# A change to a kernel

A Trainium2 kernel in raw Bass. Each change is traced through the code before it is run; then its result is given, and at the end why.

## The inputs

From the reference program:

~~~python
kernel_name = 'mk_recurrent_d1_jaxref_r8_f52d35'
~~~

The reference program's inputs, by name, type and shape:

~~~text
L0_attn_hidden_states: float32 [2, 1024, 512]
L0_attn_in_proj_w: float32 [512, 2048]
L0_attn_conv_w: float32 [1024, 4]
L0_attn_conv_b: float32 [1024]
L0_attn_x_proj_w: float32 [64, 1024]
L0_attn_dt_proj_w: float32 [1024, 32]
L0_attn_dt_bias: float32 [1024]
L0_attn_A_log: float32 [1024, 16]
L0_attn_D_param: float32 [1024]
L0_attn_out_proj_w: float32 [512, 1024]
L0_attn_dt_ln_w: float32 [32]
L0_attn_B_ln_w: float32 [16]
L0_attn_C_ln_w: float32 [16]
L0_ffn_gate_q: int32 [1376, 512]
L0_ffn_gate_scale: float32 [1376]
L0_ffn_gate_A: float32 [512, 32]
L0_ffn_gate_B: float32 [32, 1376]
L0_ffn_up_q: int32 [1376, 512]
L0_ffn_up_scale: float32 [1376]
L0_ffn_up_A: float32 [512, 32]
L0_ffn_up_B: float32 [32, 1376]
L0_ffn_down_q: int32 [512, 1376]
L0_ffn_down_scale: float32 [512]
L0_ffn_down_A: float32 [1376, 32]
L0_ffn_down_B: float32 [32, 512]
~~~

## The kernel

This version passes the check below. Parts that the changes do not touch are left out, as marked.

~~~python
from contextlib import ExitStack
import numpy as np
import concourse.bass as bass
from concourse import mybir
F32 = mybir.dt.float32
I32 = mybir.dt.int32
ALU = mybir.AluOpType
ACT = mybir.ActivationFunctionType
AX = mybir.AxisListType
P = 128
NB, L, H = 2, 1024, 512
D, NS, R, KC = 1024, 16, 32, 4
E = R + 2 * NS
I = 1376
IT = 11
IM = 126
HK, DB, TB = H // P, D // P, L // P
HALVES, DH = 2, DB // 2
CH = L // HALVES
JD = CH // P
LN_EPS, RMS_EPS = 1e-5, 1e-6
Q_ZERO, Q_STEP, LR_SCALE = 7.5, 0.005, 0.02
CW, CB, DTB, DP, AL = 0, KC, KC + 1, KC + 2, KC + 3
NCC = AL + NS
W_HALF = IT + DH
W_USES = DB + HALVES * W_HALF
FILL = 3
LATE = IT - FILL
STEPS = [("z", i, s) for i in range(DH) for s in range(2 * HK)] + [("d", j, s) for j in range(CH // P)
                                                                  for s in range(IT)]
QUARTERS = 4 * (NS - LATE)
def steps_of(p):
    return STEPS[len(STEPS) * p // QUARTERS:len(STEPS) * (p + 1) // QUARTERS]
def ends(p):
    done = []
    for kind, i, s in steps_of(p):
        if kind == "z" and s % HK == HK - 1:
            done.append(("z", i, s // HK))
# ... lines 39 to 48 stand in the diff
YG = 3
YD = TB - YA
Y_ORDER = [2, 0, 3, 4, 5, 1, 6, 7]
Y_POS = [Y_ORDER.index(tb) for tb in range(TB)]
TD_HALF = (NS - 1) * YD + TB
TC_HALF = (NS - 1) * YA
SCRATCH = 2048
LR_USES = 3 * IT
QD = 3
def prepared(m):
    return range(IT * m // (DB - 1), IT * (m + 1) // (DB - 1)) if m + 1 < DB else range(0)
A_USES = DB
M_HALF = 2 * IT + 2 * DH + JD
TH_HALF = DH + JD // 2
M_USES = HALVES * M_HALF + TB
def build(nc, x, w_in, chan, w_x, w_dt, ln_w, w_out, gu_q, gu_s, dn_q, dn_s, lr_a, lr_b, out):
    ctx = ExitStack()
    with ctx:
        def sb(name, shape, dt=F32):
            return ctx.enter_context(nc.sbuf_tensor(name, shape, dt))
        def sem(name):
            return ctx.enter_context(nc.semaphore(name))
        w_gu = nc.dram_tensor("w_gu_scratch", [IT, P, 2 * HK * IM], F32).ap()
        ss_rows = nc.dram_tensor("ss_rows_scratch", [NB, E, L], F32).ap()
        z_rows = nc.dram_tensor("z_scratch", [NB, DB, P, L], F32).ap()
        g_rows = nc.dram_tensor("g_scratch", [NB, L, H], F32).ap()
        xnT = sb("xnT", [P, HK, L])
        xc = sb("xc", [P, DB, L])
        dt = sb("dt", [P, DH, L])
        dtx = sb("dtx", [P, DH, L])
        yT = sb("yT", [P, TB, DH * P])
        hb = sb("hb", [P, 2 * DH, L])
        ub = sb("ub", [P, 2, L])
        bn = sb("bn", [P, 2, L])
        yc = sb("yc", [P, 3, YG, DH * P])
        hid = sb("hid", [P, IT, CH])
        w_dn = sb("w_dn", [P, IT, H])
        w_ts = sb("w_ts", [P, 2, 2 * HK * IM])
        th = sb("th", [P, 2, CH])
        ident = sb("ident", [P, P])
        cc = sb("cc", [P, DB, NCC])
        lnw = sb("lnw", [P, E])
        st = sb("st", [P, TB, 6])
        mv = sb("mv", [P, TB, 2])
        rs = sb("rs", [P, TB])
        nm = sb("nm", [P, TB])
        ssm = sb("ssm", [P, TB, E])
# ... lines 96 to 103 stand in the diff
        xt = hid[:, 0:TB, :]
        gt = dtx[:, :, :].rearrange("p i (s c) -> p (i s) c", c=H)
        hid_flat = hid[:, :, :].rearrange("p a c -> p (a c)")
        dt_flat = dt[:, :, :].rearrange("p a c -> p (a c)")
        dtx_flat = dtx[:, :, :].rearrange("p a c -> p (a c)")
        WT = 2 * HK * IM
        wf = hid_flat[:, 0:QD * WT].rearrange("p (t c) -> p t c", t=QD)
        qs = [a[:, t, 0:WT].bitcast(I32) for a in (ub, bn) for t in range(2)]
        la = hid_flat[0:3 * R, QD * WT:QD * WT + IT * IM]
        lb = dtx_flat[0:3 * R, 0:IT * IM]
        scales = dt_flat[:, 0:2 * IT * IM + H]
        w_is = w_ts[:, :, 0:HK * P].rearrange("p t (k j) -> p t k j", k=HK)
# ... lines 116 to 123 stand in the diff
        s_past = sem("s_past")
        s_const = sem("s_const")
        s_fc = sem("s_fc")
        s_ident = sem("s_ident")
        s_negA = sem("s_negA")
        s_prep = sem("s_prep")
        s_q = [sem(f"s_q{t}") for t in range(QD)]
        s_scl = sem("s_scl")
        s_lr = sem("s_lr")
        s_deq = sem("s_deq")
# ... lines 134 to 142 left out
        s_tact = sem("s_T_act")
# ... lines 144 to 155 left out
        s_wx = sem("s_wx")
        s_wdt = sem("s_wdt")
        s_xp = sem("s_xp")
        s_xr = sem("s_xr")
        s_xt = sem("s_xt")
        s_xpr = sem("s_xpr")
        s_sq = sem("s_sq")
        s_ms = sem("s_ms")
        s_rms = sem("s_rms")
        s_rinv = sem("s_rinv")
# ... lines 166 to 171 stand in the diff
        s_e = sem("s_e")
        s_e1 = sem("s_e1")
        s_ln = sem("s_ln")
        s_nd = sem("s_nd")
        s_rl = sem("s_rl")
        s_dt = sem("s_dt")
        s_dtx = sem("s_dtx")
        s_B = [sem("s_B0"), sem("s_B1")]
        s_u = sem("s_u")
        s_a = sem("s_a")
# ... lines 182 to 196 left out
        CREDITS = {
            "vector": [(s_af, 2), (s_mf, 2), (s_deq, QD), (s_lrr, 3), (s_xc, 2), (s_scan, 2),
                       (s_y, 1), (s_ybr, 1)],
            "scalar": [(s_tact, 2)] + [(s, 16) for s in s_wst],
# ... lines 201 to 206 left out
        def t_group(b, h, n, tb):
            return b * T_DVE + h * (NS * TB) + n * TB + tb
        def summed(b, h, n, tb):
            at = n * YD + tb if n < NS - 1 else (NS - 1) * YD + Y_POS[tb]
            return (b * HALVES + h) * TD_HALF + at
        def by_dve(n, tb):
            return n == NS - 1 or tb < YD
        def ring(n, e):
            return (2 * n + e) % 3
        def copied(b, h, n, tb):
            return (b * HALVES + h) * TC_HALF + n * YA + tb - YD
        def gathered(b, h, n):
            return 16 * ((b * HALVES + h) * (NS - 2) + n)
# ... lines 220 to 223 left out
        def landed(b, off):
            return b * (8 * W_USES) + 16 * (off // 2 + 1)
        def w_half(h, n):
            return DB + h * W_HALF + n
        def m_half(b, h, j):
            return b * M_USES + h * M_HALF + j
        def unit(b, h, n, i):
            return b * (HALVES * NS * DH) + h * NS * DH + n * DH + i
        def fg_use(b, h, n):
            return b * (HALVES * W_HALF) + h * W_HALF + n
        def m_late(b, h, kind, i, c):
            return m_half(b, h, 2 * IT + (2 * i + c if kind == "z" else 2 * DH + i))
        def th_done(b, h, kind, i, c):
            return (b * HALVES + h) * (IT + 2 * DH + JD) + IT + (2 * i + c if kind == "z" else 2 * DH + i) + 1
        def th_stored(b, h, n):
            return 16 * ((b * HALVES + h) * TH_HALF + n + 2)
        def soft_tmp(i):
            return dtx[:, i, :], [ub[:, 0, :], ub[:, 1, :], hb[:, DH, :], hb[:, DH + 3, :]][i]
        def log_tile(i):
            return psA[:, i, :] if i < 2 else soft_tmp(i)[1]
        def blk(b, h, i):
            return b * DB + h * DH + i
        def lr_bank(part):
            return psM[:, 1, :] if part == 0 else psT[:, part - 1, :]
        def b_loads(b, h, pair):
            return b * (16 * HALVES * NS // 2) + (16 * (h * NS // 2 + 1)) + pair * 16
        def give_credits(engine, name):
            for s, n in CREDITS[name]:
                engine.sem_inc(s, n)
        def after_wait(engine):
            engine.sem_inc(s_past, 1)
        block = ctx.enter_context(nc.Block())
        @block.sync
        def _(sp):
            give_credits(sp, "sync")
            def load_x(b):
# ... lines 260 to 266 stand in the diff
            def load_q(turn):
                t = turn % QD
                sp.wait_ge(s_deq, turn + 1)
                if turn % 2 == 0:
                    sp.dma_start(qs[t], gu_q[turn // 2]).then_inc(s_q[t], 16)
                else:
                    sp.dma_start(qs[t][0:IM, 0:H], dn_q[turn // 2]).then_inc(s_q[t], 16)
            load_x(0)
            sp.dma_start(cc[:, :, :], chan).then_inc(s_const, 16)
            sp.dma_start(lnw[:, :], ln_w.to_broadcast([P, E])).then_inc(s_const, 16)
            load_w_in(0, 0)
            sp.dma_start(scales[:, 0:2 * IT * IM], gu_s.to_broadcast([P, 2 * IT * IM])).then_inc(s_fc, 16)
            sp.dma_start(scales[:, 2 * IT * IM:], dn_s.to_broadcast([P, H])).then_inc(s_fc, 16)
# ... lines 280 to 286 left out
            for b in range(NB):
                for m in range(DB):
                    if m + 2 < DB:
                        load_w_in(b, m + 2)
                    if b == 0:
                        for j in prepared(m):
                            for turn in range(2 * j + QD, min(2 * j + QD + 2, 2 * IT)):
                                load_q(turn)
                def load_g(n, off, t):
                    sp.wait_ge(s_wp, w_use(b, off) + 1)
                    sp.dma_start(w_ts[:, t, :], w_gu[n]).then_inc(s_w[t], 16)
                if b == 0:
                    for t in range(QD):
# ... lines 300 to 308 stand in the diff
                        sp.wait_ge(s_u, unit(b, h, n, 0) + 4)
                        sp.dma_start(bn[:, t, :], ss_rows[b, bass.ds(n + R, 1), :].to_broadcast([P, L])).then_inc(s_B[t], 16)
                    def load_z(i):
                        off = w_half(h, IT + i)
                        sp.wait_ge(s_wp, w_use(b, off) + 1)
                        sp.dma_start(w_is[:, off % 2, :, :], w_in[DB + h * DH + i]).then_inc(s_w[off % 2], 16)
                    def store(kind, i, c):
                        t = c if kind == "z" else i % 2
                        sp.wait_ge(s_mf, m_late(b, h, kind, i, c) + 3)
                        if kind == "z":
                            place = z_rows[b, h * DH + i, :, c * CH:(c + 1) * CH]
# ... lines 320 to 331 stand in the diff
                        elif what[0] == "Z":
                            load_z(what[1])
                        elif what[0] == "G":
                            if h + 1 < HALVES:
                                load_g(what[1], w_half(h + 1, what[1]), w_half(h + 1, what[1]) % 2)
                        elif what[0] == "back":
                            sp.wait_ge(s_tfd, t_group(b, h, NS - 1, 0))
                            for t in range(2):
                                sp.wait_ge(s_ths[t], th_stored(b, h, DH - 1))
                            for i in range(DH):
                                sp.dma_start(hb[:, i, :], z_rows[b, h * DH + i]).then_inc(s_zl, 16)
# ... lines 343 to 350 stand in the diff
                                sp.dma_start(w_o, w_out).then_inc(s_wo, 16)
                        else:
                            store(*what)
                sp.wait_ge(s_u, unit(b, HALVES, 0, 0) + 8)
                for t in range(2):
                    sp.wait_ge(s_ths[t], th_stored(b, HALVES - 1, TH_HALF - 1))
                sp.dma_start(gt, g_rows[b].rearrange("(a p) h -> p a h", p=P)).then_inc(s_gl, 16)
                sp.wait_ge(s_fd, b * TB + TB)
                sp.dma_start(xt, x[b].rearrange("(a p) h -> p a h", p=P)).then_inc(s_xg, 16)
                if b + 1 < NB:
                    sp.wait_ge(s_tfd, t_group(b, HALVES, 0, 0))
                    load_small()
                    sp.wait_ge(s_yb, blk(b, HALVES, 0))
# ... lines 364 to 371 left out
        def _(pool):
            give_credits(pool, "gpsimd")
            pool.memset(ident[:, :], 0.0).then_inc(s_ident, 1)
            pool.wait_ge(s_ident, 1)
            pool.affine_select(out=ident[:, :], in_=ident[:, :], compare_op=ALU.not_equal, fill=1.0,
                               base=0, pattern=[[-1, P]], channel_multiplier=1).then_inc(s_ident, 1)
            def layer_norm(b):
                pool.wait_ge(s_nm, b + 1)
                after_wait(pool)
                for tb in range(TB):
                    pool.tensor_scalar(yT[:, tb, :], yT[:, tb, :], rs[:, tb:tb + 1], nm[:, tb:tb + 1],
                                       ALU.mult, ALU.add).then_inc(s_xn, 1)
            layer_norm(0)
            for b in range(NB):
                for h in range(HALVES):
                    def input(n, t, i):
                        pool.wait_ge(s_scan, unit(b, h, n, i) + 1)
                        pool.tensor_tensor(ub[:, i % 2, :], dtx[:, i, :], bn[:, t, :], ALU.mult).then_inc(s_u, 1)
                    pool.wait_ge(s_B[0], b_loads(b, h, 0))
                    for i in range(DH):
                        pool.wait_ge(s_dtx, blk(b, h, i) + 1)
                        input(0, 0, i)
                    def gather_y(n, e):
                        pool.wait_ge(s_tcp, copied(b, h, n, YD + e * YG + YG))
                        pool.wait_ge(s_yacc[e], gathered(b, h, n - 1))
                        pool.dma_start(yT[:, YD + e * YG:YD + e * YG + YG, :].rearrange("p a c -> p (a c)"),
                                       yc[:, ring(n, e), :, :].rearrange("p a c -> p (a c)"),
                                       accum_op=ALU.add).then_inc(s_yacc[e], 16)
                    for n in range(1, NS):
# ... lines 401 to 407 left out
                    gather_y(NS - 2, 1)
                pool.wait_ge(s_xg, 16 * b + 16)
                after_wait(pool)
                def add_x(tb):
                    pool.wait_ge(s_mf, m_half(b, HALVES, 0) + tb + 3)
                    pool.tensor_tensor(xt[:, tb, :], xt[:, tb, :], gt[:, tb, :], ALU.add).then_inc(s_o, 1)
# ... lines 414 to 418 left out
        def _(act):
            give_credits(act, "scalar")
            def layer_norm(b):
                act.wait_ge(s_mv, b * TB + TB)
                act.activation(rs[:, :], mv[:, :, 1], ACT.Sqrt, bias=LN_EPS).then_inc(s_std, 1)
                for tb in range(TB):
                    act.wait_ge(s_tfa, t_use(b, tb) + 1)
                    act.activation(xnT[:, :, tb * P:(tb + 1) * P],
                                   psT[:, tb % 2, :].rearrange("p (k t) -> p k t", k=HK),
                                   ACT.Copy).then_inc(s_tact, 1)
            act.wait_ge(s_const, 32)
            act.activation(negA, negA, ACT.Exp).then_inc(s_negA, 1)
            layer_norm(0)
            for b in range(NB):
                def start_conv(m):
                    act.wait_ge(s_wp, w_use(b, m) + 3)
                    act.wait_ge(s_xc, b * DB + m + 1)
                    act.activation(tmp[:, m % 2, :], psA[:, m % 2, :], ACT.Identity,
                                   bias=hc[:, m, KC:KC + 1], scale=hc[:, m, KC - 1:KC]).then_inc(s_acc, 1)
                act.wait_ge(s_prep, 1)
                act.wait_ge(s_y, b * DB + 1)
                start_conv(0)
                for m in range(DB):
                    act.wait_ge(s_af, a_use(b, m) + 3)
                    act.activation(xc[:, m, :], tmp[:, m % 2, :], ACT.Silu).then_inc(s_xc, 1)
                    if m + 1 < DB:
                        start_conv(m + 1)
                    if b == 0:
# ... lines 447 to 464 stand in the diff
                        e, w = soft_tmp(i)
                        v = psA[:, i % 2, :]
                        bias = cc[:, h * DH + i, DTB:DTB + 1]
                        act.wait_ge(s_dtp, k + 1)
# ... lines 469 to 475 stand in the diff
                        act.wait_ge(s_abs, k + 1)
                        act.activation(e, e, ACT.Exp, scale=-1.0).then_inc(s_e, 1)
                        act.wait_ge(s_e, k + 1)
                        if h and i == 2:
                            act.wait_ge(s_tfd, t_group(b, h, 0, 0))
                        act.activation(w, e, ACT.Identity, bias=1.0).then_inc(s_e1, 1)
                    def log(h, i):
                        k = blk(b, h, i)
                        act.wait_ge(s_e1, k + 1)
                        act.wait_ge(s_nd, k + 1)
                        act.activation(log_tile(i), soft_tmp(i)[1], ACT.Ln).then_inc(s_ln, 1)
                    def decay(n, i):
                        act.wait_ge(s_scan, unit(b, h, n, i) + 1)
                        act.activation(psA[:, i % 2, :], dt[:, i, :], ACT.Exp,
                                       scale=negA[:, h * DH + i, bass.ds(n, 1)]).then_inc(s_a, 1)
                    def tanh_gate(n, t):
                        act.wait_ge(s_fg, fg_use(b, h, n) + 1)
                        act.activation(th[0:IM, t, :], psM[0:IM, 0, :], ACT.Tanh, scale=0.5).then_inc(s_th, 1)
                    def scale_y(n, tb):
                        act.wait_ge(s_tfd, t_group(b, h, n, Y_POS[tb]) + 1)
                        if n == 0:
                            if h:
                                act.wait_ge(s_yb, blk(b, h, 0))
# ... lines 499 to 504 left out
                        act.activation(to, psT[:, Y_POS[tb] % 2, :], ACT.Copy,
                                       scale=ssm[:, tb, R + NS + n:R + NS + n + 1]).then_inc(s_tcp, 1)
                    def ahead(n):
                        tanh_gate(n, n % 2)
                    def tanh_late(kind, i, c):
                        t = c if kind == "z" else i % 2
                        if kind == "d":
                            act.wait_ge(s_fd, b * TB + h * JD + i + 1)
                        elif c == 0:
                            act.wait_ge(s_fg, fg_use(b, h, IT + i) + 1)
                        else:
                            act.wait_ge(s_wp, w_use(b, w_half(h, IT + i)) + 3)
                        if kind == "z" and i == 0:
                            n = IT - 1 - (IT - 1 - c) % 2
                            act.wait_ge(s_mf, m_half(b, h, 2 * n + 1) + 3)
                        else:
                            act.wait_ge(s_ths[t], th_stored(b, h, (i if kind == "z" else DH + i // 2) - 1))
                        act.activation(th[:, t, :], psM[:, t, :], ACT.Tanh, scale=0.5).then_inc(s_th, 1)
                    for t in range(2):
                        act.wait_ge(s_ths[t], th_stored(b, h, -1))
                    if h == 0:
                        ahead(0)
                        for i in range(DH):
# ... lines 528 to 534 stand in the diff
                        log(h, i)
                    if h:
                        ahead(0)
                    for i in range(DH):
                        act.wait_ge(s_dt, blk(b, h, i) + 1)
                        decay(0, i)
                        if i == 1:
                            ahead(2 - h)
                    if h:
                        ahead(2)
# ... lines 545 to 553 left out
                    for p in range(QUARTERS):
# ... lines 555 to 562 left out
                        if h + 1 < HALVES and LATE + p // 4 == NS - 1:
                            if p % 4 > 1:
                                one_plus_exp(h + 1, p % 4 - 2)
                            relu_abs(h + 1, p % 4)
# ... lines 567 to 571 left out
        def _(pe):
            give_credits(pe, "tensor")
            def layer_norm(b, tb):
                pe.wait_ge(s_xn, b * TB + tb + 1)
                pe.wait_ge(s_tact, t_use(b, tb) + 1)
                for k in range(HK):
                    mm = pe.transpose(psT[:, tb % 2, k * P:(k + 1) * P], yT[:, tb, k * P:(k + 1) * P], ident[:, :])
                mm.then_inc(s_tfa, 1)
            def in_proj(t, dst):
                for c in range(2):
                    for k in range(HK):
                        mm = pe.matmul(psA[:, dst, c * 512:(c + 1) * 512], w_is[:, t, k, :],
                                       xnT[:, k, c * 512:(c + 1) * 512], start=(k == 0), stop=(k == HK - 1))
                return mm
            def low_rank(j):
                pe.wait_ge(s_lrr, 3 * j + 3)
                at = slice(j * IM, (j + 1) * IM)
                for k in range(HK):
                    for gu in range(2):
                        rows = slice(gu * R, (gu + 1) * R)
                        mm = pe.matmul(lr_bank(gu)[:, k * IM:(k + 1) * IM], la[rows, k * P:(k + 1) * P],
                                       lb[rows, at], start=True, stop=True)
                        if k == HK - 1:
                            mm.then_inc(s_lr, 1)
                rows = slice(2 * R, 3 * R)
                pe.matmul(lr_bank(2)[0:IM, :], la[rows, at], lb[rows, 0:H], start=True, stop=True).then_inc(s_lr, 1)
            def gate_up(b, h, n, t, q, land):
                gu = q // 2
                if q == 0:
                    pe.wait_ge(s_w[t], land)
                if q % 2 == 0:
                    pe.wait_ge(s_mf, m_half(b, h, 2 * n + gu) + 1)
                for k in range(2 * (q % 2), 2 * (q % 2) + 2):
                    at = (gu * HK + k) * IM
                    mm = pe.matmul(psM[0:IM, gu, :], w_ts[:, t, at:at + IM],
                                   xnT[:, k, h * CH:(h + 1) * CH], start=(k == 0), stop=(k == HK - 1))
                if q % 2 == 1:
                    mm.then_inc(s_fg if gu == 0 else s_wp, 1)
# ... lines 610 to 612 left out
            for b in range(NB):
                pe.wait_ge(s_tact, t_use(b, TB) + 2)
                def x_part(m):
                    pe.wait_ge(s_w[m % 2], landed(b, m))
                    pe.wait_ge(s_af, a_use(b, m) + 1)
                    in_proj(m % 2, m % 2).then_inc(s_wp, 1)
                def x_proj(k):
                    pe.wait_ge(s_xc, b * DB + k + 3)
                    for c in range(2):
                        mm = pe.matmul(psM[c * E:(c + 1) * E, 0, :], wx[:, k, :], xc[:, k, c * CH:(c + 1) * CH],
                                       start=(k == 0), stop=(k == DB - 1))
                    return mm
# ... lines 625 to 636 left out
                            if j + 1 < IT:
                                low_rank(j + 1)
                    if m > 0:
                        x_proj(m - 1)
                x_proj(DB - 1).then_inc(s_xp, 1)
                if b == 0:
                    pe.wait_ge(s_lrr, LR_USES + 3)
                pe.wait_ge(s_xr, b + 1)
                for a in range(JD):
                    mm = pe.transpose(psT[:, 0, a * P:(a + 1) * P], xr[:, a * P:(a + 1) * P], ident[:, :])
# ... lines 647 to 675 stand in the diff
                        pe.wait_ge(s_ybr, blk(b, h - 1, i) + 1)
                        for tb in range(TB):
                            mm = pe.transpose(psT[:, tb // 4, tb % 4 * P:(tb % 4 + 1) * P],
                                              yT[:, tb, i * P:(i + 1) * P], ident[:, :])
                        mm.then_inc(s_yb, 1)
                    def turn(n, t, tb):
                        at = Y_POS[tb]
                        if at == 0:
                            pe.wait_ge(s_scan, unit(b, h, n, DH) + 2)
                            if h:
                                pe.wait_ge(s_ybr, blk(b, h, 0) + 1)
# ... lines 687 to 692 left out
                        for i in range(DH):
                            mm = pe.transpose(psT[:, at % 2, i * P:(i + 1) * P],
                                              hb[:, t * DH + i, tb * P:(tb + 1) * P], ident[:, :])
                        mm.then_inc(s_tfd, 1)
                    def z_part(i, step):
                        off = w_half(h, IT + i)
                        c, k = divmod(step, HK)
                        if step == 0:
                            pe.wait_ge(s_w[off % 2], landed(b, off))
                        if k == 0:
                            pe.wait_ge(s_mf, m_late(b, h, "z", i, c) + 1)
                        mm = pe.matmul(psM[:, c, :], w_is[:, off % 2, k, :], xnT[:, k, c * 512:(c + 1) * 512],
                                       start=(k == 0), stop=(k == HK - 1))
                        if k == HK - 1:
                            mm.then_inc(s_fg if c == 0 else s_wp, 1)
                    def down(j, k):
# ... lines 709 to 711 left out
                            pe.wait_ge(s_mf, m_half(b, h, 2 * IT - 1) + 3)
                        mm = pe.matmul(psM[:, j % 2, :], hid[0:IM, k, j * P:(j + 1) * P], w_dn[0:IM, k, :],
                                       start=(k == 0), stop=(k == IT - 1))
                        if k == IT - 1:
                            mm.then_inc(s_fd, 1)
                    if h == HALVES:
                        break
                    def ahead(n):
                        for q in range(4):
                            gate_up(b, h, n, w_half(h, n) % 2, q, landed(b, w_half(h, n)))
# ... lines 722 to 730 stand in the diff
                            gate_up(b, h, 0, w_half(h, 0) % 2, i, landed(b, w_half(h, 0)))
                    for n in range(1, FILL):
                        ahead(n)
                    for n in range(LATE):
                        for q in range(4):
                            turn(n, n % 2, Y_ORDER[2 * q])
                            turn(n, n % 2, Y_ORDER[2 * q + 1])
                            gate_up(b, h, n + FILL, w_half(h, n + FILL) % 2, q, landed(b, w_half(h, n + FILL)))
                    for p in range(QUARTERS):
                        n, q = LATE + p // 4, p % 4
                        if h + 1 < HALVES and n == NS - 1:
# ... lines 742 to 749 left out
                def out_part(tb, ks):
                    if ks[0] == 0:
                        pe.wait_ge(s_mf, m_half(b, HALVES, 0) + tb + 1)
                    for k in ks:
                        if tb == 0:
                            pe.wait_ge(s_y, b * DB + k + 2)
                        mm = pe.matmul(psM[:, tb % 2, :], xc[:, k, tb * P:(tb + 1) * P], w_o[:, k, :],
                                       start=(k == 0), stop=(k == DB - 1))
                    if ks[-1] == DB - 1:
                        mm.then_inc(s_sp, 1)
# ... lines 760 to 765 left out
                if b + 1 < NB:
                    pe.wait_ge(s_ybr, blk(b, HALVES, 0) + 1)
# ... lines 768 to 773 left out
        def _(dve):
# ... lines 775 to 777 left out
            psT_row = psT[:, :, :].rearrange("p a c -> p (a c)")
            def statistics(b):
# ... lines 780 to 782 left out
                for tb in range(TB):
                    dve.wait_ge(s_st, b * TB + tb + 1)
                    dve.bn_aggr(mv[:, tb, :], st[:, tb, :]).then_inc(s_mv, 1)
            def scale_shift(b):
                dve.wait_ge(s_std, b + 1)
                dve.reciprocal(rs[:, :], rs[:, :]).then_inc(s_rstd, 1)
                dve.wait_ge(s_rstd, b + 1)
                stt(nm[:, :], mv[:, :, 0], -1.0, rs[:, :], ALU.mult, ALU.mult).then_inc(s_nm, 1)
            def dequantise(j):
# ... lines 792 to 794 left out
                for gu in range(2):
                    sl = slice(gu * HK * IM, (gu + 1) * HK * IM)
                    at = (2 * j + gu) * IM
                    scale = scales[:, at:at + IM].rearrange("p (k i) -> p k i", k=1).to_broadcast([P, HK, IM])
                    ins = stt(wf[:, t, sl].rearrange("p (k i) -> p k i", k=HK),
                              qs[turn % QD][:, sl].rearrange("p (k i) -> p k i", k=HK), -Q_ZERO, scale, ALU.add, ALU.mult)
# ... lines 801 to 803 left out
                stt(w_dn[0:IM, j, :], qs[turn % QD][0:IM, 0:H], -Q_ZERO, scales[0:IM, 2 * IT * IM:], ALU.add,
                    ALU.mult).then_inc(s_deq, 1)
            def add_low_rank(j):
                dve.wait_ge(s_deq, 2 * j + 2 + QD)
                for gu in range(2):
                    w = wf[:, j % QD, gu * HK * IM:(gu + 1) * HK * IM]
                    dve.wait_ge(s_lr, 3 * j + gu + 1)
                    stt(w, lr_bank(gu)[:, 0:HK * IM], LR_SCALE, w, ALU.mult, ALU.add).then_inc(s_lrr, 1)
                w = w_dn[0:IM, j, :]
                dve.wait_ge(s_lr, 3 * j + 3)
                stt(w, lr_bank(2)[0:IM, :], LR_SCALE, w, ALU.mult, ALU.add).then_inc(s_lrr, 1)
            psT_row = psT[:, :, :].rearrange("p a c -> p (a c)")
# ... lines 816 to 818 left out
            dve.tensor_scalar(negA, negA, -1.0, None, ALU.mult).then_inc(s_prep, 1)
            scale_shift(0)
            dve.wait_ge(s_fc, 64)
            dve.tensor_scalar(scales, scales, Q_STEP, None, ALU.mult).then_inc(s_scl, 1)
            dve.wait_ge(s_scl, 1)
            for b in range(NB):
                def conv(m, t):
                    dve.wait_ge(s_acc, b * DB + m + 1)
                    for k in range(KC - 2, -1, -1):
                        lag = KC - 1 - k
                        if k < KC - 2:
                            dve.wait_ge(s_tap, b * (2 * DB) + 2 * m + lag - 1)
                        ins = stt(tmp[:, t, lag:L], psA[:, t, 0:L - lag], hc[:, m, k:k + 1], tmp[:, t, lag:L],
                                  ALU.mult, ALU.add)
                        ins.then_inc(s_tap if k else s_af, 1)
                for m in range(DB):
                    conv(m, m % 2)
                    if b == 0:
# ... lines 837 to 842 stand in the diff
                dve.tensor_reduce(ms[:, :, 1:3], sq_rows[:, :, R:E].rearrange("p a (g n) -> p a g n", g=2), AX.X,
                                  ALU.add).then_inc(s_ms, 1)
                dve.wait_ge(s_rms, 2 * b + 2)
# ... lines 846 to 858 stand in the diff
                        e, w = soft_tmp(i)
                        dve.wait_ge(s_e1, k + 1)
                        stt(e, w, -1.0, e, ALU.add, ALU.subtract).then_inc(s_nd, 1)
# ... lines 862 to 867 stand in the diff
                        dve.wait_ge(s_ln, k + 1)
                        dve.tensor_tensor(dt[:, i, :], log_tile(i), dt[:, i, :], ALU.add).then_inc(s_dt, 1)
                        dve.wait_ge(s_dt, k + 1)
                        dve.tensor_tensor(dtx[:, i, :], dt[:, i, :], xc[:, h * DH + i, :], ALU.mult).then_inc(s_dtx, 1)
                    def finish_y(i):
                        k, m = blk(b, h - 1, i), (h - 1) * DH + i
                        dve.wait_ge(s_yb, k + 1)
                        stt(xc[:, m, :], xc[:, m, :], cc[:, m, DP:DP + 1], psT_row, ALU.mult, ALU.add).then_inc(s_ybr, 1)
                        dve.wait_ge(s_zl, 16 * blk(b, h, 0))
                        dve.wait_ge(s_ybr, k + 2)
                        stt(xc[:, m, :], xc[:, m, :], 0.5, tmp[:, i, :], ALU.mult, ALU.mult).then_inc(s_y, 1)
                    def scan(n, t, i):
# ... lines 880 to 883 left out
                        dve.tensor_tensor_scan(hb[:, t * DH + i, :], psA[:, i % 2, :], ub[:, i % 2, :], 0.0,
                                               ALU.mult, ALU.add).then_inc(s_scan, 1)
                    def add_y(n, tb):
                        at = Y_POS[tb]
                        dve.wait_ge(s_tfd, t_group(b, h, n, at) + 1)
                        if n > 0:
# ... lines 890 to 893 left out
                            stt(yT[:, tb, :], psT[:, at % 2, :], ssm[:, tb, R + NS + n:R + NS + n + 1], yT[:, tb, :],
                                ALU.mult, ALU.add).then_inc(s_tdve, 1)
                        else:
                            dve.tensor_scalar(yT[:, tb, :], psT[:, at % 2, :], ssm[:, tb, R + NS:R + NS + 1], None,
                                              ALU.mult).then_inc(s_tdve, 1)
                    def silu_gate(n, t):
                        dve.wait_ge(s_th, (b * HALVES + h) * (IT + 2 * DH + JD) + n + 1)
                        stt(th[0:IM, t, :], th[0:IM, t, :], 1.0, psM[0:IM, 0, :], ALU.add, ALU.mult).then_inc(s_mf, 1)
                    def hidden(n, t):
                        dve.wait_ge(s_wp, w_use(b, n + w_half(h, 0)) + 3)
                        dve.wait_ge(s_mf, m_half(b, h, 2 * n) + 3)
                        stt(hid[0:IM, n, :], th[0:IM, t, :], 0.5, psM[0:IM, 1, :], ALU.mult, ALU.mult).then_inc(s_mf, 1)
                    def silu_late(kind, i, c):
                        t = c if kind == "z" else i % 2
                        dve.wait_ge(s_th, th_done(b, h, kind, i, c))
                        stt(th[:, t, :], th[:, t, :], 1.0, psM[:, t, :], ALU.add, ALU.mult).then_inc(s_mf, 1)
                    def slot(n):
                        for i in range(DH):
                            scan(n + 1, 1 - n % 2, i)
                            for tb in Y_ORDER[2 * i:2 * i + 2]:
                                if by_dve(n, tb):
                                    add_y(n, tb)
                            if i == DH - 1:
                                silu_gate(n + FILL, (n + FILL) % 2)
                            if i == 0:
                                hidden(n + FILL - 1, (n + FILL - 1) % 2)
                    if h == HALVES:
                        for i in range(DH):
# ... lines 922 to 939 stand in the diff
                        drive(3)
                        scan(0, 0, 2)
                        scan(0, 0, 3)
                    else:
                        lost(1, 1)
                        finish_y(0)
                        finish_y(1)
                        lost(1, 2)
                        finish_y(2)
                        lost(1, 3)
# ... lines 950 to 954 left out
                        hidden(0, 0)
# ... lines 956 to 960 left out
                        hidden(1, 1)
# ... lines 962 to 965 left out
                    else:
                        dve.wait_ge(s_yb, blk(b, h, 0))
                    for n in range(LATE):
                        slot(n)
                    for p in range(QUARTERS):
                        n, q = LATE + p // 4, p % 4
                        if n + 1 < NS:
# ... lines 973 to 980 left out
                        if p == 0:
                            hidden(IT - 1, (IT - 1) % 2)
                    if h + 1 < HALVES:
                        lost(h + 1, 0)
# ... lines 985 to 987 left out
                for tb in range(TB):
                    dve.wait_ge(s_sp, b * TB + tb + 1)
                    stt(gt[:, tb, :], psM[:, tb % 2, :], 0.5, gt[:, tb, :], ALU.mult, ALU.mult).then_inc(s_mf, 1)
# ... lines 991 to 994 left out
def kernel(**inputs):
# ... lines 996 to 1011 left out
    data = {
# ... lines 1013 to 1016 left out
        "w_dt": arr(A + "dt_proj_w").T,
# ... lines 1018 to 1029 left out
    args.append(nc.dram_tensor("out_dram", (NB, L, H), F32, kind="ExternalOutput").ap())
# ... lines 1031 to 1033 left out
~~~

## The check

Each version is built for the chip and then run in the instruction-level simulator with its race detector on. The run must end, and the outputs must be finite and agree with the reference within bounds. A version can fail by a data race, a semaphore race, a deadlock, NaN or inf, wrong values, a read of memory that it has not written, or a refusal by the build. The simulator fills memory that was never written with NaN and refuses most reads of bytes that still belong to an earlier tile.

## Change 1, to the kernel above

~~~diff
--- before.py
+++ after.py
@@ -39,10 +39,10 @@
         if kind == "d" and s == IT - 1:
             done.append(("d", i, 0))
     return done
-SP_LATE = [("B", 8), ("Z", 0), ("B", 9), ("Z", 1), ("B", 10), ("z", 0, 0), ("Z", 2), ("z", 0, 1), ("B", 11),
-           ("z", 1, 0), ("Z", 3), ("z", 1, 1), ("B", 12), ("z", 2, 0), ("z", 2, 1), ("B", 13), ("z", 3, 0),
-           ("z", 3, 1), ("G", 0), ("G", 1), ("B", 14), ("d", 0, 0), ("B", 15), ("w",), ("d", 1, 0), ("back",), ("W",), ("d", 2, 0),
-           ("d", 3, 0)]
+SP_LATE = [("B", 9), ("Z", 0), ("B", 10), ("Z", 1), ("B", 11), ("z", 0, 0), ("Z", 2), ("z", 0, 1),
+           ("B", 12), ("z", 1, 0), ("Z", 3), ("z", 1, 1), ("z", 2, 0), ("B", 13), ("z", 2, 1), ("z", 3, 0),
+           ("B", 14), ("z", 3, 1), ("G", 0), ("G", 1), ("B", 15), ("d", 0, 0), ("d", 1, 0), ("w",), ("back",), ("W",),
+           ("d", 2, 0), ("d", 3, 0)]
 T_ACT = TB + 2
 T_DVE = HALVES * NS * TB
 YA = 6
@@ -96,8 +96,10 @@
         ms = sb("ms", [P, TB, 3])
         tmp = hb
         wx = hb[:, DH, 0:DB * E].rearrange("p (k e) -> p k e", e=E)
-        ssT = hb[0:E, DH + 1, :]
-        wdt = hb[0:R, DH + 2, 0:D]
+        ssT = [hb[c * R:(c + 1) * R, DH + 1, 0:CH] for c in range(HALVES)]
+        wdt = [hb[c * R:(c + 1) * R, DH + 2, 0:DH * P] for c in range(HALVES)]
+        ssB = hb[0:NS, DH - 1, :]
+        twice = hb[:, DH - 2, 0:TB * HALVES * R].rearrange("p (a c) -> p a c", c=HALVES * R)
         sq = hb[:, DH + 3, 0:TB * E].rearrange("p (c a e) -> p c a e", c=2, e=E)
         xr = hb[:, DH + 3, TB * E:TB * E + CH]
         w_o = dt[:, :, :].rearrange("p i (s c) -> p (i s) c", c=H)
@@ -116,8 +118,8 @@
         hc = cc[:, :, CW:CB + 1]
         negA = cc[:, :, AL:AL + NS]
         yc_first = yc[:, 0, :, :].rearrange("p a c -> p (a c)")
-        ssT1 = yc_first[0:R, 0:L]
-        wdt1 = yc_first[0:R, L:L + DH * P]
+        ssT1 = [yc_first[c * R:(c + 1) * R, 0:CH] for c in range(HALVES)]
+        wdt1 = [yc_first[c * R:(c + 1) * R, CH:CH + DH * P] for c in range(HALVES)]
         psA = ctx.enter_context(nc.psum_tensor("psA", [P, 2, L], F32))
         psT = ctx.enter_context(nc.psum_tensor("psT", [P, 2, 512], F32))
         psM = ctx.enter_context(nc.psum_tensor("psM", [P, 2, 512], F32))
@@ -166,6 +168,8 @@
         s_sn1 = sem("s_sn1")
         s_sn = sem("s_sn")
         s_bst = sem("s_bst")
+        s_bt = sem("s_bt")
+        s_bc = sem("s_bc")
         s_dtp = sem("s_dtp")
         s_dtr = sem("s_dtr")
         s_abs = sem("s_abs")
@@ -260,7 +264,8 @@
                 sp.dma_start(yT[:, :, :], x[b].rearrange("(a p) h -> p a h", p=P)).then_inc(s_x, 16)
             def load_small():
                 sp.dma_start(wx, w_x).then_inc(s_wx, 16)
-                sp.dma_start(wdt, w_dt).then_inc(s_wdt, 16)
+                for c in range(HALVES):
+                    sp.dma_start(wdt[c], w_dt[:, 0:DH * P]).then_inc(s_wdt, 16)
             def load_w_in(b, m):
                 sp.wait_ge(s_wp, w_use(b, m) + 1)
                 sp.dma_start(w_is[:, m % 2, :, :], w_in[m]).then_inc(s_w[m % 2], 16)
@@ -300,9 +305,12 @@
                         sp.wait_ge(s_wst[t], 16 + 16 * len(range(t, IT, QD)))
                 for t in range(2):
                     load_g(t, w_half(0, t), t)
+                sp.wait_ge(s_bc, b + 1)
+                sp.dma_start(ss_rows[b, R:R + NS, :], ssB).then_inc(s_bst, 16)
                 sp.wait_ge(s_tact, t_use(b, TB + 2) + 2)
-                sp.dma_start(ss_rows[b], ssT).then_inc(s_bst, 16)
-                sp.wait_ge(s_bst, 16 * b + 16)
+                for c in range(HALVES):
+                    sp.dma_start(ss_rows[b, 0:R, c * CH:(c + 1) * CH], ssT[c]).then_inc(s_bst, 16)
+                sp.wait_ge(s_bst, 48 * b + 48)
                 after_wait(sp)
                 for h in range(HALVES):
                     def load_b(n, t):
@@ -320,12 +328,13 @@
                         else:
                             place = g_rows[b, (h * JD + i) * P:(h * JD + i + 1) * P, :]
                         sp.dma_start(place, th[:, t, :]).then_inc(s_ths[t], 16)
+                    load_b(0, 0)
                     for n in range(2, FILL):
                         load_g(n, w_half(h, n), w_half(h, n) % 2)
                     with sp.Fori(0, LATE // 2) as g:
                         for t in range(2):
-                            load_b(2 * g + t, t)
                             load_g(2 * g + (FILL + t), 2 * g + (w_half(h, FILL) + t), (w_half(h, FILL) + t) % 2)
+                            load_b(2 * g + (1 + t), 1 - t)
                     for what in SP_LATE:
                         if what[0] == "B":
                             load_b(what[1], what[1] % 2)
@@ -343,8 +352,9 @@
                         elif what[0] == "w":
                             if h + 1 < HALVES:
                                 sp.wait_ge(s_yacc[1], gathered(b, h, NS - 3))
-                                sp.dma_start(wdt1, w_dt[:, DH * P:]).then_inc(s_wdt, 16)
-                                sp.dma_start(ssT1, ss_rows[b, 0:R, :]).then_inc(s_wdt, 16)
+                                for c in range(HALVES):
+                                    sp.dma_start(ssT1[c], ss_rows[b, 0:R, c * CH:(c + 1) * CH]).then_inc(s_wdt, 16)
+                                    sp.dma_start(wdt1[c], w_dt[:, DH * P:]).then_inc(s_wdt, 16)
                         elif what[0] == "W":
                             if h + 1 == HALVES:
                                 sp.wait_ge(s_a, unit(b, HALVES, 0, 0))
@@ -447,18 +457,19 @@
                         for j in prepared(m):
                             act.wait_ge(s_lrr, 3 * j + 5)
                             act.dma_start(w_gu[j], wf[:, j % QD, :]).then_inc(s_wst[j % QD], 16)
+                act.activation(rs[:, 0:1], mv[:, 0:1, 1], ACT.Sqrt, bias=LN_EPS).then_inc(s_past, 1)
                 act.wait_ge(s_xp, b + 1)
                 act.activation(xr, psM[:, 0, :], ACT.Copy).then_inc(s_xr, 1)
                 v = psT[:, 0, :].rearrange("p (a c e) -> p c a e", c=2, e=E)
                 act.wait_ge(s_xt, b + 1)
                 act.activation(sq, v, ACT.Square).then_inc(s_sq, 1)
-                act.activation(ssm[:, :, :].rearrange("p (c a) e -> p c a e", c=2), v, ACT.Copy).then_inc(s_xpr, 1)
                 act.wait_ge(s_ms, 2 * b + 2)
                 act.activation(ms[:, :, 0:1], ms[:, :, 0:1], ACT.Sqrt, bias=RMS_EPS, scale=1.0 / R).then_inc(s_rms, 1)
                 act.activation(ms[:, :, 1:3], ms[:, :, 1:3], ACT.Sqrt, bias=RMS_EPS, scale=1.0 / NS).then_inc(s_rms, 1)
+                act.activation(rs[:, 0:1], mv[:, 0:1, 1], ACT.Exp, scale=-1.0).then_inc(s_past, 1)
                 for t in range(2):
                     act.wait_ge(s_tfa, t_use(b, TB + t) + 1)
-                    act.activation(ssT[:, t * 512:(t + 1) * 512], psT[0:E, t, :], ACT.Copy).then_inc(s_tact, 1)
+                    act.activation(ssT[t], psT[t * R:(t + 1) * R, t, :], ACT.Copy).then_inc(s_tact, 1)
                 for h in range(HALVES):
                     def relu_abs(h, i):
                         k = blk(b, h, i)
@@ -469,7 +480,8 @@
                         if b and k % DB == 0:
                             act.wait_ge(s_o, b * TB)
                         act.activation(e, v, ACT.Abs, bias=bias).then_inc(s_abs, 1)
-                        act.activation(dt[:, i, :], v, ACT.Relu, bias=bias).then_inc(s_dtr, 1)
+                        if h:
+                            act.activation(dt[:, i, :], v, ACT.Relu, bias=bias).then_inc(s_dtr, 1)
                     def one_plus_exp(h, i):
                         k = blk(b, h, i)
                         e, w = soft_tmp(i)
@@ -528,7 +540,7 @@
                             relu_abs(0, i)
                     for i in range(2 * h, DH):
                         one_plus_exp(h, i)
-                        if h == 0 and i == 1:
+                        if h == 0 and i == 2:
                             ahead(1)
                     act.wait_ge(s_dtr, blk(b, h, DH))
                     for i in range(DH):
@@ -647,29 +659,34 @@
                 mm.then_inc(s_xt, 1)
                 for q in range(2):
                     gate_up(b, 0, 0, 0, q, landed(b, w_half(0, 0)))
-                pe.wait_ge(s_sn, b + 1)
+                pe.wait_ge(s_sn1, b + 1)
                 for t in range(2):
                     pe.wait_ge(s_tact, t_use(b, TB + t) + 1)
                     after_wait(pe)
                     for a in range(TB // 2):
-                        mm = pe.transpose(psT[0:E, t, a * P:(a + 1) * P], ssm[:, t * TB // 2 + a, :], ident[:, :])
+                        mm = pe.transpose(psT[0:2 * R, t, a * P:(a + 1) * P], twice[:, t * TB // 2 + a, :], ident[:, :])
                     mm.then_inc(s_tfa, 1)
                 pe.wait_ge(s_tact, t_use(b, TB + 2) + 2)
+                def turn_b_rows():
+                    pe.wait_ge(s_sn, 2 * b + 2)
+                    for a in range(TB):
+                        mm = pe.transpose(psT[0:NS, a // JD, a % JD * P:(a % JD + 1) * P], ssm[:, a, R:R + NS],
+                                          ident[:, :])
+                    mm.then_inc(s_bt, 1)
                 for h in range(HALVES + 1):
                     def dt_proj(h, i):
                         if i == 0:
-                            pe.wait_ge(s_wdt, b * 48 + 16 + 32 * h)
+                            pe.wait_ge(s_wdt, b * 96 + 32 + 64 * h)
                             pe.wait_ge(s_af, a_use(b, DB) + 2)
                         if h and i < 2:
                             pe.wait_ge(s_scan, unit(b, h, 0, i))
                         if i > 1:
+                            pe.wait_ge(s_abs, blk(b, h, i - 1))
                             pe.wait_ge(s_dtr, blk(b, h, i - 1))
-                        for c in range(2):
-                            if h:
-                                w, r = wdt1[:, i * P:(i + 1) * P], ssT1[:, c * 512:(c + 1) * 512]
-                            else:
-                                w, r = wdt[:, i * P:(i + 1) * P], ssT[0:R, c * 512:(c + 1) * 512]
-                            mm = pe.matmul(psA[:, i % 2, c * 512:(c + 1) * 512], w, r, start=True, stop=True)
+                        for c in range(HALVES):
+                            w, r = (wdt1[c], ssT1[c]) if h else (wdt[c], ssT[c])
+                            mm = pe.matmul(psA[:, i % 2, c * CH:(c + 1) * CH], w[:, i * P:(i + 1) * P], r,
+                                           start=True, stop=True)
                         mm.then_inc(s_dtp, 1)
                     def turn_back(i):
                         pe.wait_ge(s_tdve, summed(b, h, 0, 0))
@@ -722,9 +739,12 @@
                     if h == 0:
                         dt_proj(0, 0)
                         dt_proj(0, 1)
+                        turn_b_rows()
                         for i in range(2, DH):
-                            gate_up(b, 0, 0, 0, i, landed(b, w_half(0, 0)))
                             dt_proj(0, i)
+                        for q in range(2, 4):
+                            gate_up(b, 0, 0, 0, q, landed(b, w_half(0, 0)))
+                        pe.wait_ge(s_bc, b + 1)
                     else:
                         for i in range(DH):
                             turn_back(i)
@@ -837,6 +857,11 @@
                         for j in prepared(m):
                             dequantise(j)
                             add_low_rank(j)
+                dve.wait_ge(s_xt, b + 1)
+                dve.tensor_tensor(ssm[:, :, :].rearrange("p (c a) e -> p c a e", c=2),
+                                  psT[:, 0, :].rearrange("p (a c e) -> p c a e", c=2, e=E),
+                                  lnw[:, :].rearrange("p (c a e) -> p c a e", c=1, a=1).to_broadcast([P, 2, JD, E]),
+                                  ALU.mult).then_inc(s_xpr, 1)
                 dve.wait_ge(s_sq, b + 1)
                 sq_rows = sq.rearrange("p c a e -> p (c a) e")
                 dve.tensor_reduce(ms[:, :, 0:1], sq_rows[:, :, 0:R], AX.X, ALU.add).then_inc(s_ms, 1)
@@ -846,13 +871,13 @@
                 dve.reciprocal(ms[:, :, :], ms[:, :, :]).then_inc(s_rinv, 1)
                 dve.wait_ge(s_rinv, b + 1)
                 dve.wait_ge(s_xpr, b + 1)
-                for g, (lo, hi) in enumerate([(0, R), (R, R + NS), (R + NS, E)]):
+                dve.tensor_tensor(twice.rearrange("p a (c r) -> p a c r", c=HALVES),
+                                  ssm[:, :, 0:R].rearrange("p a (c r) -> p a c r", c=1).to_broadcast([P, TB, HALVES, R]),
+                                  ms[:, :, 0:1].rearrange("p a (c r) -> p a c r", c=1).to_broadcast([P, TB, HALVES, R]),
+                                  ALU.mult).then_inc(s_sn1, 1)
+                for g, (lo, hi) in enumerate([(R, R + NS), (R + NS, E)]):
                     dve.tensor_tensor(ssm[:, :, lo:hi], ssm[:, :, lo:hi],
-                                      ms[:, :, g:g + 1].to_broadcast([P, TB, hi - lo]), ALU.mult).then_inc(s_sn1, 1)
-                dve.wait_ge(s_sn1, 3 * b + 3)
-                dve.tensor_tensor(ssm[:, :, :], ssm[:, :, :],
-                                  lnw[:, :].rearrange("p (a e) -> p a e", a=1).to_broadcast([P, TB, E]), ALU.mult
-                                  ).then_inc(s_sn, 1)
+                                      ms[:, :, g + 1:g + 2].to_broadcast([P, TB, hi - lo]), ALU.mult).then_inc(s_sn, 1)
                 for h in range(HALVES + 1):
                     def lost(h, i):
                         k = blk(b, h, i)
@@ -862,6 +887,11 @@
                         dve.wait_ge(s_nd, k + 1)
                         dve.wait_ge(s_dtr, k + 1)
                         dve.tensor_tensor(dt[:, i, :], dt[:, i, :], e, ALU.subtract).then_inc(s_rl, 1)
+                    def relu(i):
+                        k = blk(b, 0, i)
+                        dve.wait_ge(s_dtp, k + 1)
+                        dve.tensor_scalar(dt[:, i, :], psA[:, i % 2, :], cc[:, i, DTB:DTB + 1], 0.0,
+                                          ALU.add, ALU.max).then_inc(s_dtr, 1)
                     def drive(i):
                         k = blk(b, h, i)
                         dve.wait_ge(s_rl, k + 1)
@@ -922,18 +952,24 @@
                             finish_y(i)
                         break
                     if h == 0:
+                        relu(0)
                         silu_gate(0, 0)
+                        relu(1)
+                        dve.wait_ge(s_bt, b + 1)
+                        dve.tensor_copy(ssB, psT_row[0:NS, :]).then_inc(s_bc, 1)
+                        relu(2)
+                        relu(3)
                         lost(0, 0)
                         dve.wait_ge(s_out, b * (TB * 16) + 16)
                         hidden(0, 0)
                         lost(0, 1)
+                        lost(0, 2)
                         silu_gate(1, 1)
-                        lost(0, 2)
                         lost(0, 3)
+                        hidden(1, 1)
                         drive(0)
                         drive(1)
                         scan(0, 0, 0)
-                        hidden(1, 1)
                         drive(2)
                         scan(0, 0, 1)
                         silu_gate(2, 0)
~~~

### Trace

1. The hunks in order.
- `SP_LATE` is reordered and starts at B9.
- `ssT`, `wdt`, `ssT1` and `wdt1` become pairs on partitions 0:32 and 32:64. `ssB` sits in hb slot 3 and `twice` in hb slot 2 (8·64 = 512 columns).
- Semaphores `s_bt` and `s_bc` are new.
- The SP loads two copies of `w_dt`, and stores `ssB` and then two `ssT` halves. `s_bst` now counts 48 per batch.
- `load_b(0, 0)` comes first and the loop is shifted by one. "w" issues four DMAs.
- ACT gets two dummy table activations on `rs`, loses the `ssm` copy, and copies `ssT` per half. Its Relu runs only for h=1.
- PE transposes `twice`, adds `turn_b_rows`, and runs `dt_proj` from row pairs.
- DVE scales `ssm` by `lnw` straight from psT, builds `twice`, runs `relu(i)` and copies `ssB`.

2. Arithmetic. The old order was v·rinv·lnw; the new one is v·lnw, then ·rinv per group. `sq` still squares the raw v. Groups g=0,1 now use `ms[:, :, g + 1:g + 2]` for B and C, and `twice` uses column 0. The products agree up to rounding.

3. Shapes. `twice[:, a, :]` has 64 columns, so psT[0:64, t] holds the R rows twice. ACT takes `psT[t * R:(t + 1) * R, t, :]` into partitions 32t, so the partitions match. `wdt[c]` and `ssT[c]` both start at partition 32c. Outputs for c=0 and c=1 fall in different 2 KiB banks of psA, so the two row tiles never share a bank. `ssT1` and `wdt1` take 1024 of the 1536 columns in yc slot 0. The DVE patterns have at most three free dims. `twice` reads `ssm` after `s_xpr`.

4. Do `twice` and `ssB` collide with hb users? `tmp` slots 0 and 1 serve the conv; wx is slot 4, `ssT` 5, `wdt` 6, `sq` and `xr` 7. Scan(0,0,2) overwrites slot 2 only after PE's transposes, through `s_tfa`, `s_tact`, dt_proj and `s_dtp`. Scan(0,0,3) needs ub, hence `s_B`, and that load is issued after `sp.wait_ge(s_bst, 48 * b + 48)`, so the `ssB` store has landed. In batch 1, slots 2 and 3 last held z, read by DVE's own finish_y.

5. psT reuse. `turn_b_rows` follows `pe.wait_ge(s_tact, t_use(b, TB + 2) + 2)` and `s_sn` at 2b+2 (two increments per batch). DVE copies both banks after `s_bt`. PE waits `s_bc` before the first `turn`.

6. Counts. `s_wdt`: 32 from load_small plus 64 from "w" is 96 per batch; waits are 96b+32 and 96b+96. `s_dtr` is incremented by DVE for h=0 and ACT for h=1. Can they mix? ACT's come after `s_dtp` of half 1, whose projections follow all of half 0's relus, so each wait meets a fixed set. `s_past` has no printed wait.

7. Is there a cycle at the start of h=0? PE runs dt_proj 0 and 1, then turn_b_rows, then dt_proj(2), which needs one Abs and one Relu done. DVE runs relu(0), then silu_gate(0), whose tanh needs only the `gate_up` q=0,1 issued earlier; then relu(1), the `s_bt` wait, the copy, and relu(2), relu(3). Neither side waits on a later instruction of the other. `gate_up` q=2 needs s_mf at 2, which the credits give. ACT's `ahead(1)` after i=2 needs PE `ahead(1)`, whose gate half needs silu_gate(0). DVE's lost(0,2) before silu_gate(1) needs only one_plus_exp(0,2), issued before ACT's `ahead(1)`. hidden(1) needs up(1), which needs hidden(0). This closes.

8. SP loop. Trip g=0 issues G3, B1, G4, B2; g=2 issues G7, B5, G8, B6; g=3 issues G9, B7, G10, B8. Parity `1 - t` gives odd n slot 1. G5 waits for gate_up(3), in the turns of n=0; B3 behind it is needed in slot(2). G10 waits for gate_up(8) in n=5, and B8 is needed in slot(7). No starvation.

9. Late list. There are 76 steps over 32 quarters: z ends at p = 1, 3, 5, 6, 8, 10, 11, 13 and d at 18, 22, 27, 31. B(n) is needed near p = 4(n-9). Before B13 (p=16) the latest store is z(2,0) at 8; before B14 (20) it is z(3,0) at 11; before B15 (24) it is z(3,1) at 13. d(0) reuses th 0, and z(3,0) is stored ahead of B14. "w" sits after d(1) at p=22 and is needed at about 28. Its `gathered(b, h, NS - 3)` covers the last user of ring slot 0, n=13, e=1, since (27)%3 = 0.

10. The `rs` dummies. Pool's reads of `rs` precede them through s_xn, PE, `s_tfa`. They write only `rs[:, 0:1]`, and layer_norm rewrites all of `rs` from `mv` before the next use. Values are finite.

11. DVE `relu` and PSUM reuse. It reads psA after `s_dtp`. dt_proj(i>1) waits both `s_abs` and `s_dtr`, so neither reader is overrun. log and decay follow `s_dtr` at blk+4. The dt area held scales (DVE's own reads) or w_o, whose matmuls finished under `s_sp`.

12. Two engines on one bank? ACT `sq` reads psT bank 0 after `s_xt`, and DVE's `ssm` multiply reads it after the same `s_xt`, unordered. Abs and `relu` read psA alike. The Trainium skill's PSUM page states that ScalarE and VectorE reads of one bank and quadrant can collide on silicon. Both are reads of stable data, with no write between them. Whether the check's detector counts two reads as a conflict is not settled by the printed lines; a conventional race needs a write.

13. Weighing: values, counts, buffer lifetimes and wait chains all close. The riskiest new accesses are the paired PSUM reads of step 12; their later overwrites are closed by `pe.wait_ge(s_abs, ...)` beside `s_dtr`, and by `s_sn1` behind `s_sq`. If anything fails first it would be that bank sharing, reported as a race. A pass is the likelier forecast, with that doubt open.

Verdict before the run: it passes the check (chance of passing: 60 in 100).

### Result

The version failed with a data race.

~~~text
PsumBankConflict: PSUM bank conflict (core 0): Activation READ(psT) and the earlier DVE READ(psT) both use PSUM bank 4, partitions 0-31, and nothing orders them: the earlier instruction is DVE instruction #111 and engine Activation is only synchronized with DVE instructions through #110.
Prior Instruction I-8454 : DVE TensorTensor wait:S[s_xt]>=1 out=[dt.float32@ssm_set:[[512, 128], [1, 512]]] in=[dt.float32@psT_set:[[1024, 128], [64, 2], [128, 4], [1, 64]], dt.float32@lnw_set:[[64, 128], [0, 2], [0, 4], [1, 64]]] op=AluOpType.mult  update:S[s_xpr]++1
Current Instruction I-1805 : ACT Activation wait:S[s_xt]>=1 out=[dt.float32@hb_set+7168:[[8192, 128], [1, 512]]] in=[dt.float32@psT_set:[[1024, 128], [64, 2], [128, 4], [1, 64]], 0, 1, 0] func=ActivationFunctionType.Square  update:S[s_sq]++1
~~~

## Trying a fix

Step 12 named both unordered pairs. PSUM bank 4, partitions 0-31, is psT row 0: I-1805 is ACT's Square and I-8454 is DVE's `ssm` product, instruction #111. Both wait only on `s_xt`. The second pair, Abs and `relu`, shares `s_dtp`; both need an order.

~~~diff
--- before.py
+++ after.py
@@ -859,4 +859,5 @@
                             add_low_rank(j)
                 dve.wait_ge(s_xt, b + 1)
+                dve.wait_ge(s_sq, b + 1)
                 dve.tensor_tensor(ssm[:, :, :].rearrange("p (c a) e -> p c a e", c=2),
                                   psT[:, 0, :].rearrange("p (a c e) -> p c a e", c=2, e=E),
@@ -891,4 +892,5 @@
                         k = blk(b, 0, i)
                         dve.wait_ge(s_dtp, k + 1)
+                        dve.wait_ge(s_abs, k + 1)
                         dve.tensor_scalar(dt[:, i, :], psA[:, i % 2, :], cc[:, i, DTB:DTB + 1], 0.0,
                                           ALU.add, ALU.max).then_inc(s_dtr, 1)
~~~

`s_sq` puts DVE's product behind Square, and `s_abs` at k+1 puts each `relu` behind its Abs. No cycle is visible: Square precedes every wait on DVE's sums, and Abs needs only PE's projection and the earlier relus. No count changes. The remaining risk is a second fault, hidden because the run stopped in batch 0 before the new transposes, row pairs and reordered loads. Chance of passing: 77 in 100.

The patched version passed the check.

The run confirms that the two added waits satisfy the check, though the patched version was not run on a chip. The patch cures the conflict: the two readers of a pair can no longer overlap. Each `relu` now also waits for what ACT must do before its Abs. The `relu` wait was never tested alone. The forecast's "Abs needs only PE's projection and the earlier relus" is false: in batch 1 the first Abs also waits for `s_o` at `b * TB`, and `ahead(0)` stands before it on ACT.

## Why change 1 failed

The rule is on the Trainium skill's PSUM page: two engines must not access one bank × quadrant at once, reads against reads included, and the check enforces it.

Before the change ACT made both reads of each pair, Square with Copy and Abs with Relu, so no second engine was there.

On a chip, overlapping ScalarE and VectorE reads raised `PSUM_COLLISION` on 20 of 20 measured executes, and readers mostly got wrong data.

The trace in hindsight. Step 12 found the pairs and dropped them: "Both are reads of stable data, with no write between them" and "a conventional race needs a write". The page it cited counts reads against reads. The printed lines do not state the detector's rule, but the page's rule and the shared waits were reason enough to forecast a failure.

Step 11 checked that `dt_proj` cannot overrun the readers, not reader against reader. The conflict of `relu(i)` with Abs is real by the same rule, but no run reported it: the first conflict stopped the check, and the patched version orders both pairs. There `relu` waits `s_abs` at k+1, so for h=0 `s_dtr` implies that Abs is done. For h=1 ACT issues Abs ahead of Relu. The `s_abs` wait in `dt_proj` is therefore redundant but harmless.

Of step 13's "all close", the values, counts and lifetimes are not contradicted by the passing run. What it missed was order between readers. The late-list counts in step 9 recount correctly.

To carry over. When a change puts two accesses to one PSUM bank and quadrant on different engines, for example by moving one of two reads from ScalarE to VectorE, check that semaphore waits order the one after the other. A shared wait on the producer does not, and two unordered reads do conflict.
